# A change to a kernel

A Trainium2 kernel in raw Bass. Each change is traced through the code before it is run; then its result is given, and at the end why.

## The inputs

From the reference program:

~~~python
kernel_name = 'mk_early_fusion_d1_tok_img1024_r4_fcfea9'
~~~

The reference program's inputs, by name, type and shape:

~~~text
x: float32 [32, 3, 96, 96]
txt: float32 [32, 128, 256]
L0_tok_W: float32 [768, 256]
L0_attn_Wq: float32 [256, 256]
L0_attn_bq: float32 [256]
L0_attn_Wk: float32 [256, 256]
L0_attn_bk: float32 [256]
L0_attn_Wv: float32 [256, 256]
L0_attn_bv: float32 [256]
L0_attn_Wo: float32 [256, 256]
L0_attn_bo: float32 [256]
L0_ffn_g_shared: float32 [256]
L0_ffn_W1_s: float32 [2, 256, 1024]
L0_ffn_b1_s: float32 [2, 1024]
L0_ffn_W2_s: float32 [2, 1024, 256]
L0_ffn_b2_s: float32 [2, 256]
L0_ffn_g_routed: float32 [256]
L0_ffn_W1_r: float32 [8, 256, 1024]
L0_ffn_b1_r: float32 [8, 1024]
L0_ffn_W2_r: float32 [8, 1024, 256]
L0_ffn_b2_r: float32 [8, 256]
L0_ffn_centroids: float32 [256, 8]
~~~

## The kernel

This version passes the check below. Parts that the changes do not touch are left out, as marked.

~~~python
import concourse.bass as bass
from concourse import mybir
from contextlib import ExitStack
F32 = mybir.dt.float32
F16 = mybir.dt.float16
BF16 = mybir.dt.bfloat16
I32 = mybir.dt.int32
ACT = mybir.ActivationFunctionType
ALU = mybir.AluOpType
AX = mybir.AxisListType.X
P = 128
BATCH, CHANNELS, IMAGE, PATCH = 32, 3, 96, 16
# ... lines 13 to 19 left out
HEADS, HD = 16, 16
HG = P // HD
# ... lines 22 to 26 left out
def reached(value, n):
    return not isinstance(value, int) or value >= n
# ... lines 29 to 33 left out
def patch_embed(nc, x, W, patches, txt, A, T):
    NT = BATCH * NPATCH // P
    PER = 3
    with ExitStack() as ctx:
# ... lines 38 to 53 left out
        t_done, t_copied, mm_done, h_copied, h_stored = (
            sem("t_done"), sem("t_copied"), sem("mm_done"), sem("h_copied"), sem("h_stored"))
# ... lines 56 to 59 left out
        with nc.Block() as block:
# ... lines 61 to 91 left out
            def _(dve):
# ... lines 93 to 95 left out
                with dve.Fori(0, NT // PER) as r:
                    for u in range(PER):
                        dve.wait_ge(t_done, r * PER + u + 1)
# ... lines 99 to 105 left out
            def _(act):
                for n, y in enumerate(range(1, GRID, 2)):
                    act.wait_ge(plane_in[y], 16)
                    act.activation(dst[:, y], src[:, y], ACT.Copy).then_inc(reordered_a, 1)
                with act.Fori(0, NT // PER) as r:
                    for u in range(PER):
                        act.wait_ge(mm_done, r * PER + u + 1)
                        act.activation(h_out[:, bass.ds(r * PER + u, 1), :].rearrange("p a d -> p (a d)"),
                                       ps[6 + u % 2][:, 0:D], ACT.Copy).then_inc(h_copied, 1)
            @block.tensor
            def _(pe):
                pe.wait_ge(row_in[0], 16)
                pe.wait_ge(tok_w_in, 16)
                for r in range(NT // PER):
                    for u in range(PER):
# ... lines 121 to 127 left out
                        mm.then_inc(t_done, 1)
# ... lines 129 to 134 left out
                            mm = pe.matmul(ps[6 + u % 2][:, 0:D], rowsT[:, u, k * P:(k + 1) * P], w_sb[:, k, :],
                                           start=k == 0, stop=k == FLAT // P - 1)
                        mm.then_inc(mm_done, 1)
def moments_of(dve, stats, mean, squares, gap, sem, count):
    dve.tensor_tensor(gap[:], stats[:, :, 1], stats[:, :, 4], ALU.subtract)
    dve.tensor_tensor(mean[:], stats[:, :, 1], stats[:, :, 4], ALU.add)
    dve.tensor_tensor(squares[:], stats[:, :, 2], stats[:, :, 5], ALU.add).then_inc(sem, 1)
    dve.wait_ge(sem, count + 1)
    dve.tensor_tensor(gap[:], gap[:], gap[:], ALU.mult)
    dve.tensor_scalar(mean[:], mean[:], 0.5, None, ALU.mult).then_inc(sem, 1)
    dve.wait_ge(sem, count + 2)
    dve.scalar_tensor_tensor(squares[:], gap[:], D / 4, squares[:], ALU.mult, ALU.add).then_inc(sem, 1)
    dve.wait_ge(sem, count + 3)
def row_statistics(dve, stats, rows, sem):
    def one(i):
        row = lambda t: t[:, bass.ds(i, 1), :].rearrange("p a d -> p (a d)")
        dve.bn_stats(row(stats), row(rows)).then_inc(sem, 1)
    count = rows.shape[1]
    with dve.Fori(0, count // 4) as i:
        for u in range(4):
            one(4 * i + u)
    for i in range(count // 4 * 4, count):
        one(i)
def attention(nc, A, T, w1s, w2s):
    STEPS = 2 * BATCH
    GD = HG * HD
    PAIRS = HG // 2
    HALF = P // 2
    VW = HD + 1
    HI, LO = 0, 1
    with ExitStack() as ctx:
        sb = lambda n, s, d=F32: ctx.enter_context(nc.sbuf_tensor(n, s, d))
        sem = lambda n: ctx.enter_context(nc.semaphore(n))
        NB = BATCH + 2
        h_text, stats, w_in, b_in, bo = (T[n] for n in ("h_text", "ln_stats", "attn_w_in", "attn_b", "bo"))
        assert h_text.shape[1] == NB
        h_patch = sb("h_patch", [NPATCH, NB, D])
        mean = sb("ln_mean", [P, 2 * NB])
        mean_gap = sb("ln_mean_gap", [P, 2 * NB])
        rstd = sb("ln_rstd", [P, 2 * NB])
        expo = sb("ln_expo", [P, 2 * NB])
        w = sb("attn_w", [P, 4, 2, KD, D], F16)
        big, big_all = sb("attn_big", [P, 7]), sb("attn_big_all", [P, 7])
        power, inv_power = sb("attn_power", [P, 4]), sb("attn_inv_power", [P, 4])
        w_scale, b_scale, back = sb("attn_w_scale", [P, 4]), sb("attn_b_scale", [P, 3]), sb("attn_back", [P, 2])
        head_of = sb("head_of", [P, HG], F16)
        one = sb("attn_one", [P, 2 * KD], F16)
        causal = sb("causal", [P, 4, TEXT], BF16)
        causal_p = sb("causal_p", [P, HG, NPATCH], BF16)
        identb = sb("identb", [P, P], BF16)
        xn = sb("xn", [P, D])
        xn_p = sb("xn_p", [NPATCH, D])
        x = [sb(f"xT{i}", [P, 2, KD, SEQ + 2 * HALF], F16) for i in range(2)]
        qk = [sb(f"qk{i}", [P, 2, 2, SEQ], F16) for i in range(2)]
        kbd = [sb(f"kbd{i}", [P, 2, HG, SEQ], F16) for i in range(2)]
        v_t = [sb(f"v_t{i}", [P, 2, HEADS, VW], F16) for i in range(2)]
        v_p = [sb(f"v_p{i}", [P, 2, HEADS // 2, 2, VW], F16) for i in range(2)]
        e_tt = [sb(f"e_tt{i}", [P, HG, TEXT]) for i in range(2)]
        e_p = [sb(f"e_p{i}", [P, 2, HG, HALF]) for i in range(2)]
        top = sb("top", [P, 2, HG])
        eT_tt = sb("eT_tt", [P, 2, HG, P], F16)
        eT_tp = sb("eT_tp", [P, 2, PAIRS, P], F16)
        eT_pp = sb("eT_pp", [P, 2, PAIRS, NPATCH], F16)
        inv, inv_p = sb("inv", [P, HG]), sb("inv_p", [NPATCH, HG])
        o, o_p = sb("attn_o", [P, D]), sb("attn_o_p", [NPATCH, D])
        oT = sb("attn_oT", [P, 2, KD, SEQ], F16)
        hb = [sb(f"hb{i}", [P, D]) for i in range(2)]
        hb_p = [sb(f"hb_p{i}", [NPATCH, D]) for i in range(2)]
        h2 = [sb(f"h2_{i}", [P, D]) for i in range(2)]
        h2_p = [sb(f"h2_p{i}", [NPATCH, D]) for i in range(2)]
        sc = ctx.enter_context(nc.psum_tensor("at_scores", [P, HG, TEXT], F32))
        sc_p = ctx.enter_context(nc.psum_tensor("at_scores_p", [P, 2, 512], F32))
        turn = [ctx.enter_context(nc.psum_tensor(f"at_turn{i}", [P, 512], F32)) for i in range(2)]
        x_ps, v_ps = (ctx.enter_context(nc.psum_tensor(n, [P, 512], F32)) for n in ("at_x", "at_v"))
        text_out = v_ps[:, 0:2 * HG * VW].rearrange("p (h a c) -> p h a c", h=HG, a=2)
        o_sum = sb("attn_o_sum", [P, HG, HD])
        top_t = sc_p[:, 0, HG * NPATCH:HG * NPATCH + HG]
        w_ps = [sc_p[:, 0], sc_p[:, 1], turn[0][:], turn[1][:]]
        ZROWS = T["xg"].shape[0] // (BATCH // 2)
        assert ZROWS * (BATCH // 2) == T["xg"].shape[0] and ZROWS * D % P == 0
# ... lines 215 to 221 stand in the diff
        with nc.Block() as block:
            @block.sync
            def _(sp):
                sp.dma_start(h_patch[:, 0:BATCH], T["patch_h"].rearrange("(b p) d -> p b d", p=NPATCH)).then_inc(S["rows_in"], 16)
            @block.gpsimd
            def _(g):
                g.memset(h_patch[:, BATCH:], 0.0).then_inc(S["gap_zeroed"], 1)
                g.memset(expo[:], -0.5).then_inc(S["gap_zeroed"], 1)
                g.wait_ge(S["bigs"], 1)
                g.partition_all_reduce(big_all[:], big[:], P, bass.bass_isa.ReduceOp.max).then_inc(S["reduced"], 1)
                def root(n):
                    own = slice(n * NB, (n + 1) * NB)
                    g.wait_ge(S["eps_done"], n + 1)
                    g.tensor_tensor(rstd[:, own], rstd[:, own], expo[:, own], ALU.pow)
                g.wait_ge(S["gap_zeroed"], 2)
                root(0)
                g.memset(zeros[:], 0.0)
                g.memset(causal[:], 0.0)
                g.memset(causal_p[:], 0.0)
                g.memset(head_of[:], 1.0)
                g.memset(one[:], 1.0)
                g.memset(identb[:], 0.0)
                for i in range(2):
                    g.memset(x[i][:], 0.0)
                    g.memset(e_p[i][:], 0.0)
                    g.memset(v_t[i][:, LO], 0.0)
                    g.memset(v_t[i][:, HI], 1.0)
                    last = g.memset(v_p[i][:], 0.0)
                last.then_inc(S["consts_done"], 1)
                g.wait_ge(S["consts_done"], 1)
                g.affine_select(out=causal[:], in_=causal[:], compare_op=ALU.is_ge, fill=MASK,
                                base=0, pattern=[[0, 4], [-1, TEXT]], channel_multiplier=1)
                g.affine_select(out=causal_p[:], in_=causal_p[:], compare_op=ALU.is_ge, fill=MASK,
                                base=0, pattern=[[0, HG], [-1, NPATCH]], channel_multiplier=1)
                g.affine_select(out=identb[:], in_=identb[:], compare_op=ALU.not_equal, fill=1.0,
                                base=0, pattern=[[-1, P]], channel_multiplier=1)
                g.affine_select(out=head_of[:], in_=head_of[:], compare_op=ALU.is_ge, fill=0.0,
                                base=0, pattern=[[-HD, HG]], channel_multiplier=1).then_inc(S["consts_done"], 1)
                g.wait_ge(S["consts_done"], 2)
                g.affine_select(out=head_of[:], in_=head_of[:], compare_op=ALU.is_ge, fill=0.0,
                                base=HD - 1, pattern=[[HD, HG]], channel_multiplier=-1).then_inc(S["consts_done"], 1)
                root(1)
            @block.vector
            def _(dve):
                n_link = [0]
                def link(ins):
                    ins.then_inc(S["chain"], 1)
                    n_link[0] += 1
                    dve.wait_ge(S["chain"], n_link[0])
                def moments(n, count):
                    own = slice(n * NB, (n + 1) * NB)
                    moments_of(dve, stats[:, n], mean[:, own], rstd[:, own], mean_gap[:, own], S["bn_done"], count)
                    dve.tensor_scalar(rstd[:, own], rstd[:, own], 1.0 / D, LN_EPS, ALU.mult, ALU.add).then_inc(S["eps_done"], 1)
                dve.tensor_reduce(big[:, 0:4], w_in[:].rearrange("p n k d -> p n (k d)"), AX, ALU.max, apply_absolute_value=True)
                dve.tensor_reduce(big[:, 4:7], b_in[:], AX, ALU.max, apply_absolute_value=True).then_inc(S["bigs"], 1)
                moments(0, 0)
                dve.wait_ge(S["reduced"], 1)
                link(dve.scalar_tensor_tensor(big_all[:, 0:3], big_all[:, 0:3], float(D), big_all[:, 4:7], ALU.mult, ALU.add))
                dve.tensor_scalar(big_all[:, 0:2], big_all[:, 0:2], 1e-5, None, ALU.max)
                link(dve.tensor_scalar(big_all[:, 2:4], big_all[:, 2:4], 1e-15, None, ALU.max))
                link(dve.tensor_scalar(power[:].bitcast(I32), big_all[:, 0:4].bitcast(I32), 0x7F800000, None, ALU.bitwise_and))
                link(dve.reciprocal(inv_power[:], power[:]))
                dve.tensor_scalar(w_scale[:, 0:3], inv_power[:, 0:3], QKV_SCALE / XA_SCALE, None, ALU.mult)
                dve.tensor_scalar(w_scale[:, 3:4], inv_power[:, 3:4], WO_SCALE, None, ALU.mult)
                dve.tensor_scalar(b_scale[:], inv_power[:, 0:3], QKV_SCALE, None, ALU.mult)
                dve.scalar_tensor_tensor(back[:, 0:1], power[:, 0:1], HD ** -0.5 / QKV_SCALE ** 2, power[:, 1:2], ALU.mult, ALU.mult)
                link(dve.scalar_tensor_tensor(back[:, 1:2], power[:, 2:3], 1 / (QKV_SCALE * WO_SCALE), power[:, 3:4], ALU.mult, ALU.mult))
                link(dve.tensor_tensor(b_in[:], b_in[:], b_scale[:].unsqueeze(2).to_broadcast([P, 3, KD]), ALU.mult))
                dve.wait_ge(S["rows_in"], 16)
                dve.wait_ge(S["gap_zeroed"], 1)
                row_statistics(dve, stats[0:NPATCH, 1], h_patch, S["bn_done"])
                dve.wait_ge(S["bn_done"], 3 + NB)
                moments(1, 3 + NB)
                dve.wait_ge(S["consts_done"], 1)
                for i in range(2):
                    for n in range(2):
                        dve.memset(v_p[i][n * HALF:(n + 1) * HALF, HI, :, n, HD:VW], 1.0)
                for n in range(4):
                    dve.wait_ge(S["w_high"], n + 1)
                    flat = lambda part: w[:, n, part].rearrange("p k d -> p (k d)")
                    dve.scalar_tensor_tensor(flat(LO), w_ps[n], w_scale[:, n:n + 1], flat(HI), ALU.mult, ALU.subtract).then_inc(S["w_low"], 1)
            @block.scalar
            def _(act):
                act.wait_ge(S["chain"], 6)
                for n in range(4):
                    act.wait_ge(S["w_turned"], n + 1)
                    act.activation(w[:, n, HI].rearrange("p k d -> p (k d)"), w_ps[n], ACT.Copy, scale=w_scale[:, n:n + 1]).then_inc(S["w_high"], 1)
# ... lines 309 to 317 left out
        PASSES = ((HI, HI), (HI, LO), (LO, HI))
# ... lines 319 to 338 left out
        def values_of(part, par):
            both = [(v_t[par][:, part, :, 0:HD], v_ps[:, 0:D].rearrange("p (h c) -> p h c", h=HEADS))]
            for n in range(2):
                rows = slice(n * HALF, (n + 1) * HALF)
                src = v_ps[rows, D:2 * D].rearrange("p (j h c) -> p j h c", h=2, c=HD)
                both.append((v_p[par][rows, part, :, n, 0:HD], src[:, :, n, :]))
            return both
        with nc.Block() as block:
            @block.tensor
            def _(pe):
# ... lines 349 to 372 left out
                def turn_text(q, projected):
                    for n in range(2):
# ... lines 375 to 378 left out
                        mm.then_inc(S["t_done"], 1)
                def turn_patches(q):
# ... lines 381 to 383 left out
                    mm.then_inc(S["t_done"], 1)
# ... lines 385 to 388 left out
                    mm.then_inc(S["t_done"], 1)
                def attend_text(par, g):
                    for h in range(HG):
                        pe.matmul(text_out[:, h, :, :], eT_tt[:, HI, h, :], v_t[par][:, :, g * HG + h, :], start=h == 0, stop=False)
                        pe.matmul(text_out[:, h, HI, :], eT_tt[:, LO, h, :], v_t[par][:, HI, g * HG + h, :], start=False, stop=False)
                def attend_patches(par, g):
# ... lines 395 to 398 left out
                    for j in range(PAIRS):
                        pair = slice(2 * j, 2 * j + 2)
                        values = v_p[par][:, :, g * PAIRS + j].rearrange("p a h c -> p h a c")
                        pe.matmul(text_out[:, pair, :, :], eT_tp[:, HI, j, :], values, start=False, stop=False)
                        mm = pe.matmul(text_out[:, pair, HI, :], eT_tp[:, LO, j, :], values[:, :, HI, :], start=False, stop=j == PAIRS - 1)
                    mm.then_inc(S["o_done"], 1)
                def turn_o():
# ... lines 406 to 409 left out
                    mm.then_inc(S["ot_done"], 1)
                def out_project():
# ... lines 412 to 414 left out
                    mm.then_inc(S["wo_done"], 1)
                def patch_scores(s, q):
                    pe.wait_ge(S["kbd_ready"], s + 1)
                    if reached(s, 1):
                        pe.wait_ge(S["shifted"], s)
# ... lines 420 to 422 left out
                    product(out[1], lambda a: qk[q][:, 0, a, 0:P], lambda c: kbd[q][:, c, :, PAT], False).then_inc(S["s_done"], 1)
                def text_scores(q):
                    for heads in QUADS:
                        pe.matmul(sc[:, heads, :], identb[:], causal[:], start=True, stop=False)
                        product(sc[:, heads, :], lambda a: qk[q][:, 0, a, TXT], lambda c: kbd[q][:, c, heads, TXT], False).then_inc(S["s_done"], 1)
                def step(s, b, u, i, live=True):
                    g, a, q = u % 2, s - 2, u % 2
                    lagged = reached(s, 2) and not (isinstance(s, int) and s >= STEPS + 2)
                    if lagged:
                        pe.wait_ge(S["exp_done"], a + 1)
                        turn_text(q, b - 1 if g == 1 and reached(b, 2) else None)
                    if reached(s, 3):
                        pe.wait_ge(S["o_ready"], s - 2)
                    if g == 0 and reached(b, 2):
                        turn_o()
                    if g == 1 and live:
                        pe.wait_ge(S["x_doubled"], b + 1)
                        values((u // 2) % 2)
                    if live:
                        pe.wait_ge(S["x_lo"], b + 1 + g)
                        pe.wait_ge(S["qk_lo"], s + 1)
                        queries_keys((u + 1) // 2 % 2, (u + 1) % 2)
                        patch_scores(s, q)
                    if lagged:
                        pe.wait_ge(S["t_lo"], ROUNDS * a + 2)
                        turn_patches(q)
                    if live:
                        text_scores(q)
                    if lagged:
                        pe.wait_ge(S["t_lo"], ROUNDS * a + 4)
                    if g == 0 and reached(b, 2):
                        pe.wait_ge(S["ot_lo"], b - 1)
                        out_project()
                    if lagged:
                        if g == 0:
                            pe.wait_ge(S["v_lo"], b)
                        elif live:
                            pe.wait_ge(S["v_lo"], b + 1)
                        attend_text((u // 2 + 1) % 2, g)
                        attend_patches((u // 2 + 1) % 2, g)
                    if g == 0 and live:
                        pe.wait_ge(S["qk_lo"], s + 2)
                        turn_xn(b + 1)
                turn_xn(0)
                pe.wait_ge(S["x_lo"], 1)
                queries_keys(0, 0)
                run(pe, step, lambda s, b, u: step(s, b, u, 0, False))
            @block.scalar
            def _(act):
                def turned_high(a, n):
                    act.wait_ge(S["t_done"], ROUNDS * a + n + 1)
                    to, src = turned(HI, n)
                    act.activation(to, src, ACT.Copy, scale=E_SCALE).then_inc(S["t_hi"], 1)
                def exponential(t):
                    return act.activation(t, t, ACT.Exp, scale=back[0:t.shape[0], 0:1])
                def x_high(b, par):
                    act.wait_ge(S["xt_done"], b + 1)
                    act.activation(x[par][:, HI, :, 0:SEQ], x_ps[:, 0:KD * SEQ].rearrange("p (k c) -> p k c", k=KD),
                                   ACT.Copy, scale=XA_SCALE).then_inc(S["x_hi"], 1)
                def qk_high(s, q):
                    act.wait_ge(S["qk_done"], s + 1)
                    for n in range(2):
                        last = act.activation(qk[q][:, n, HI, :], x_ps[:, n * SEQ:(n + 1) * SEQ], ACT.Identity, bias=b_in[:, n, q:q + 1])
                    last.then_inc(S["qk_hi"], 1)
                def step(s, b, u, i, live=True):
                    g, a = u % 2, s - 2
                    lagged = reached(s, 2) and not (isinstance(s, int) and s >= STEPS + 2)
                    if lagged:
                        turned_high(a, 0)
                        turned_high(a, 1)
                    if g == 0 and reached(b, 2):
                        act.wait_ge(S["ot_done"], b - 1)
                        for k in range(KD):
                            last = act.activation(oT[:, HI, k], v_ps[:, k * SEQ:(k + 1) * SEQ], ACT.Identity, bias=b_in[:, 2, k:k + 1])
                        last.then_inc(S["ot_hi"], 1)
                    if g == 1 and live:
                        act.wait_ge(S["v_done"], b + 1)
                        for to, src in values_of(HI, u // 2 % 2):
                            last = act.activation(to, src, ACT.Copy)
                        last.then_inc(S["v_hi"], 1)
                    if live:
                        qk_high(s + 1, (u + 1) % 2)
                    exp = reached(s, 1) and (live or u == 0)
                    if exp:
                        act.wait_ge(S["shifted"], s)
                        exponential(exponents((u + 1) % 2)[0])
                    if lagged:
                        turned_high(a, 2)
                        turned_high(a, 3)
                    if exp:
# ... lines 513 to 518 stand in the diff
                qk_high(0, 0)
                run(act, step, lambda s, b, u: step(s, b, u, 0, False))
            @block.gpsimd
            def _(g):
                def blocks(s, q):
                    g.wait_ge(S["qk_lo"], s + 1)
                    for part in (HI, LO):
                        last = g.tensor_tensor(kbd[q][:, part], qk[q][:, 1, part].unsqueeze(1).to_broadcast([P, HG, SEQ]),
                                               head_of[:].unsqueeze(2).to_broadcast([P, HG, SEQ]), ALU.mult)
                    last.then_inc(S["kbd_ready"], 1)
                def normed(b):
                    row = lambda t: t[:, bass.ds(b, 1), :].rearrange("p a d -> p (a d)")
                    sets = ((xn, h_text, b, P), (xn_p, h_patch, NB + b, NPATCH))
                    for out, src, col, n in sets:
                        last = g.tensor_tensor(out[:], row(src), mean[0:n, bass.ds(col, 1)].to_broadcast([n, D]), ALU.subtract)
                    last.then_inc(S["centred"], 1)
                    g.wait_ge(S["centred"], b + 1)
                    for out, _, col, n in sets:
                        last = g.tensor_tensor(out[:], out[:], rstd[0:n, bass.ds(col, 1)].to_broadcast([n, D]), ALU.mult)
                    last.then_inc(S["xn_ready"], 1)
                def doubled(b, par):
                    g.wait_ge(S["x_lo"], b + 1)
                    t = x[par][:].rearrange("p a k c -> p (a k) c")
                    per = [P, 2 * KD, 2, NPATCH]
                    g.tensor_tensor(t[:, :, SEQ:].rearrange("p a (n c) -> p a n c", n=2)[:, :, :, 0:NPATCH],
                                    t[:, :, PAT].unsqueeze(2).to_broadcast(per),
                                    one[:].unsqueeze(2).unsqueeze(3).to_broadcast(per), ALU.mult).then_inc(S["x_doubled"], 1)
                def step(s, b, u, i):
                    blocks(s + 1, (u + 1) % 2)
                    if u % 2 == 0:
                        doubled(b + 1, (u // 2 + 1) % 2)
                    else:
                        g.wait_ge(S["xt_done"], b + 2)
                        normed(b + 2)
                        if reached(b, 2):
                            g.wait_ge(S["h2_ready"], b - 1)
                        row = lambda t: t[:, bass.ds(b, 1), :].rearrange("p a d -> p (a d)")
                        g.tensor_tensor(hb[u // 2][:], row(h_text), bo[:], ALU.add)
                        g.tensor_tensor(hb_p[u // 2][:], row(h_patch), bo[0:NPATCH], ALU.add).then_inc(S["hb_ready"], 1)
                normed(0)
                doubled(0, 0)
                g.wait_ge(S["xt_done"], 1)
                normed(1)
                blocks(0, 0)
                run(g, step, lambda s, b, u: None)
            @block.vector
            def _(dve):
                def low(to, src, high, factor=None, bias=None):
                    if bias is not None:
                        return dve.scalar_tensor_tensor(to, src, bias, high, ALU.add, ALU.subtract)
                    return dve.scalar_tensor_tensor(to, src, factor, high, ALU.mult, ALU.subtract)
                def turned_low(a, n):
                    dve.wait_ge(S["t_hi"], ROUNDS * a + n + 1)
                    (to, src), (high, _) = turned(LO, n), turned(HI, n)
                    low(to, src, high, E_SCALE).then_inc(S["t_lo"], 1)
                def x_low(b, par):
                    dve.wait_ge(S["x_hi"], b + 1)
                    low(x[par][:, LO, :, 0:SEQ], x_ps[:, 0:KD * SEQ].rearrange("p (k c) -> p k c", k=KD),
                        x[par][:, HI, :, 0:SEQ], XA_SCALE).then_inc(S["x_lo"], 1)
                def qk_low(s, q):
                    dve.wait_ge(S["qk_hi"], s + 1)
                    for n in range(2):
                        last = low(qk[q][:, n, LO, :], x_ps[:, n * SEQ:(n + 1) * SEQ], qk[q][:, n, HI, :], bias=b_in[:, n, q:q + 1])
                    last.then_inc(S["qk_lo"], 1)
                by_patches = sc_p[:, :, 0:HG * NPATCH].rearrange("p r (h k) -> p r h k", h=HG)
                def largest_patches(s):
                    dve.wait_ge(S["s_done"], 3 * s + 1)
                    dve.tensor_reduce(top[:], by_patches, AX, ALU.max)
                def largest_text(s):
                    for n, heads in enumerate(QUADS):
                        dve.wait_ge(S["s_done"], 3 * s + 2 + n)
                        last = dve.tensor_reduce(top_t[:, heads], sc[:, heads, :], AX, ALU.max)
                    last.then_inc(S["maxed"], 1)
                    dve.wait_ge(S["maxed"], 2 * s + 1)
                    dve.tensor_tensor(top[:, 0], top[:, 0], top_t, ALU.max).then_inc(S["maxed"], 1)
                def shift(s, q):
                    dve.wait_ge(S["maxed"], 2 * s + 2)
                    dve.tensor_tensor(e_tt[q][:], sc[:], top[:, 0].unsqueeze(2).to_broadcast([P, HG, TEXT]), ALU.subtract)
                    dve.tensor_tensor(e_p[q][:, :, :, 0:NPATCH], by_patches, top[:].unsqueeze(3).to_broadcast([P, 2, HG, NPATCH]),
                                      ALU.subtract).then_inc(S["shifted"], 1)
                def divide(a, g):
                    dve.wait_ge(S["o_done"], a + 1)
                    patch_out = v_ps[0:NPATCH, 2 * HG * VW:3 * HG * VW].rearrange("p (h c) -> p h c", c=VW)
# ... lines 602 to 611 stand in the diff
                    last.then_inc(S["o_ready"], 1)
                def residual(b, par, old):
                    dve.wait_ge(S["wo_done"], b + 1)
                    dve.wait_ge(S["hb_ready"], b + 1)
                    if reached(old, 1):
                        dve.wait_ge(h2_stored[par], 32 * old)
                    dve.scalar_tensor_tensor(h2[par][:], turn[1][:, 0:D], back[:, 1:2], hb[par][:], ALU.mult, ALU.add)
                    dve.scalar_tensor_tensor(h2_p[par][:], turn[1][0:NPATCH, D:2 * D], back[0:NPATCH, 1:2], hb_p[par][:],
                                             ALU.mult, ALU.add).then_inc(S["h2_ready"], 1)
                def step(s, b, u, i, live=True):
                    g, a = u % 2, s - 2
                    lagged = reached(s, 2) and not (isinstance(s, int) and s >= STEPS + 2)
                    if reached(s, 1) and (live or u == 0):
                        shift(s - 1, (u + 1) % 2)
                    if lagged:
                        turned_low(a, 0)
                        turned_low(a, 1)
                    if g == 1 and live:
                        dve.wait_ge(S["v_hi"], b + 1)
                        for (to, src), (high, _) in zip(values_of(LO, u // 2 % 2), values_of(HI, u // 2 % 2)):
                            last = dve.tensor_tensor(to, src, high, ALU.subtract)
                        last.then_inc(S["v_lo"], 1)
                    if g == 0 and reached(b, 2):
                        dve.wait_ge(S["ot_hi"], b - 1)
                        for k in range(KD):
                            last = low(oT[:, LO, k], v_ps[:, k * SEQ:(k + 1) * SEQ], oT[:, HI, k], bias=b_in[:, 2, k:k + 1])
                        last.then_inc(S["ot_lo"], 1)
                    if live:
                        qk_low(s + 1, (u + 1) % 2)
                        largest_patches(s)
                    if lagged:
                        turned_low(a, 2)
                        turned_low(a, 3)
                    if live:
                        largest_text(s)
                    if g == 0 and reached(b, 2):
                        residual(b - 2, u // 2 % 2, i - 1)
                    if lagged:
                        divide(a, g)
                    if g == 0 and live:
                        x_low(b + 1, (u // 2 + 1) % 2)
                x_low(0, 0)
                qk_low(0, 0)
                run(dve, step, lambda s, b, u: step(s, b, u, BATCH // 2, False))
            @block.sync
            def _(sp):
                shared_and_zeros(sp, A, T, w1s, w2s, zeros, S["shared_in"], S["rest_zeroed"])
                with sp.Fori(0, BATCH // 2) as i:
                    sp.dma_start(T["xg"][bass.ds(i * ZROWS, ZROWS), :].rearrange("r d -> (r d)").rearrange("(p q) -> p q", p=P), zeros[:]).then_inc(S["zeroed"], 16)
                    for par in range(2):
                        b = 2 * i + par
                        sp.wait_ge(S["h2_ready"], b + 1)
                        sp.dma_start(T["h2"][bass.ds(b * SEQ + NPATCH, TEXT), :], h2[par][:]).then_inc(h2_stored[par], 16)
                        sp.dma_start(T["h2"][bass.ds(b * SEQ, NPATCH), :], h2_p[par][:]).then_inc(h2_stored[par], 16)
                for par in range(2):
                    sp.wait_ge(h2_stored[par], 16 * BATCH)
                sp.wait_ge(S["zeroed"], 16 * (BATCH // 2))
                sp.wait_ge(S["rest_zeroed"], 32)
                sp.wait_ge(S["shared_in"], 16 * 2 * SHARED)
def shared_and_zeros(sp, A, T, w1, w2, zeros, shared_in, rest_zeroed):
    for e in range(SHARED):
        sp.dma_start(w1[:, e].rearrange("p n k c -> p (n k c)").bitcast(F32).rearrange("p (k c) -> p k c", k=KD),
                     A["W1_s"][e].rearrange("(k p) c -> p k c", p=P)).then_inc(shared_in, 16)
        sp.dma_start(w2[:, e].rearrange("p n j d -> p (n j d)").bitcast(F32).rearrange("p (j d) -> p j d", j=HJ),
                     A["W2_s"][e].rearrange("(j p) d -> p j d", p=P)).then_inc(shared_in, 16)
    for name in ("xn", "base"):
        rest = T[name][TOKENS:, :]
        sp.dma_start(rest.rearrange("(p q) d -> p (q d)", p=P), zeros[:, 0:rest.shape[0] * D // P]).then_inc(rest_zeroed, 16)
EXPERTS, SHARED, TOP = 8, 2, 2
HID = 1024
HJ = HID // P
TILE = 256
BLK = TILE // P
NT = (TOP * TOKENS + EXPERTS * (TILE - 1)) // TILE
GROUPS = -(-TOKENS // TILE)
RMS_EPS = 1.1920929e-07
X_SCALE = 1024.0
def router(nc, A, T, w1s, w2s):
    with ExitStack() as ctx:
        sb = lambda n, s, d=F32: ctx.enter_context(nc.sbuf_tensor(n, s, d))
# ... lines 692 to 708 left out
        before, ones = sb("r_before", [P, P]), sb("r_ones", [P, P])
# ... lines 710 to 725 left out
        S = {n: ctx.enter_context(nc.semaphore(n)) for n in names}
        xn_stored = [ctx.enter_context(nc.semaphore(f"xn_stored{i}")) for i in range(RING)]
        with nc.Block() as block:
# ... lines 729 to 774 left out
            def _(pe):
# ... lines 776 to 779 left out
                def turn(t, v):
                    u = v % 2
                    pe.wait_ge(S["xn_ready"], t + 1)
                    if reached(t, 2):
# ... lines 784 to 787 left out
                def logits(t, u):
                    pe.wait_ge(S["xT_ready"], t + 1)
                    if reached(t, 2):
# ... lines 791 to 811 left out
            def _(act):
# ... lines 813 to 817 left out
                def turned(t, u):
                    act.wait_ge(S["turned"], t + 1)
                    act.activation(xT[u][:].rearrange("p k c -> p (k c)"), ps[u][:, 0:D], ACT.Copy).then_inc(S["xT_ready"], 1)
                def scaled(t, u):
                    act.wait_ge(S["logits_done"], t + 1)
                    act.activation(rest[:, bass.ds(t, 1), :].rearrange("p a e -> p (a e)"), ps[2 + u][:, 0:EXPERTS],
                                   ACT.Copy, scale=inv_r[:, bass.ds(t, 1)]).then_inc(S["scaled"], 1)
# ... lines 825 to 945 left out
class Weights:
# ... lines 947 to 958 left out
        self.S = {n: ctx.enter_context(nc.semaphore(n + which)) for n in
                  "gain_in topped chain bigs reduced scaled staged hi_done lo_done".split()}
# ... lines 961 to 965 left out
    def load(self, sp, e, second):
        for part in range(self.PARTS):
# ... lines 968 to 973 left out
            elif reached(e, 1):
# ... lines 975 to 999 left out
        S, top, big, count = self.S, self.top, self.big, self.count
# ... lines 1001 to 1008 left out
        S, big_all, power, scale = self.S, self.big_all, self.power, self.scale
# ... lines 1010 to 1031 left out
    def stage(self, act, e):
        if e == 0:
            act.wait_ge(self.S["scaled"], 1)
        for part in range(self.PARTS):
            _, factor, _ = self.halves(e, part)
            act.activation(self.raw[e * self.PARTS + part][:], whole(self.w1, self.w2, e, part), ACT.Copy, scale=factor).then_inc(self.S["staged"], 1)
    def high(self, act, e, part):
        src, factor, to = self.halves(e, part)
        if self.held:
            act.wait_ge(self.S["staged"], self.PARTS * (e + 1))
            act.activation(to(0), self.raw[e * self.PARTS + part][:], ACT.Copy).then_inc(self.S["hi_done"], 1)
# ... lines 1043 to 1046 left out
        act.activation(to(0), src, ACT.Copy, scale=factor).then_inc(self.S["hi_done"], 1)
# ... lines 1048 to 1058 left out
def experts(nc, A, T, w1s, w2s, w1r, w2r, out):
    HI, LO = 0, 1
# ... lines 1061 to 1079 left out
    with ExitStack() as ctx:
# ... lines 1081 to 1100 left out
        S = {n: sem(n) for n in ("row_in base_in b2_in x_turned xh_ready xl_ready h_done gelu_done h_ready staged "
                                 "y_done y_ready stored first_added added").split()}
# ... lines 1103 to 1113 left out
        with nc.Block() as block:
# ... lines 1115 to 1218 left out
            def _(pe):
# ... lines 1220 to 1225 left out
                def up(n, t, w1_at, cols=TILE):
                    pe.wait_ge(S["xl_ready"], t + 1)
                    for p in range(4):
                        if reached(n, 1):
                            pe.wait_ge(S["gelu_done"], 4 * n + p - 3)
                        for j2 in range(2):
                            o = pair[p][:, j2, 0:cols]
                            col = slice((2 * p + j2) * P, (2 * p + j2 + 1) * P)
                            for k in range(KD):
                                pe.matmul(o, w1_at(HI, k, col), xh[:, k, 0:cols], start=k == 0, stop=False)
                                pe.matmul(o, w1_at(HI, k, col), xl[:, k, 0:cols], start=False, stop=False)
                                mm = pe.matmul(o, w1_at(LO, k, col), xh[:, k, 0:cols], start=False, stop=k == KD - 1)
                        mm.then_inc(S["h_done"], 1)
                def down(n, q, t, w2_at, first, last, count=BLK):
                    pe.wait_ge(S["h_ready"], 4 * n + 4)
                    if first and reached(t, 1):
                        pe.wait_ge(S["y_ready"], t)
                    for j in range(HJ):
                        for b in range(count):
                            o, col = y_ps[:, b, :], slice(b * P, (b + 1) * P)
                            pe.matmul(o, hh[q][:, j, col], w2_at(HI, j), start=first and j == 0 and b == 0, stop=False)
                            pe.matmul(o, hh[q][:, j, col], w2_at(LO, j), start=False, stop=False)
# ... lines 1248 to 1270 left out
                def shared_tile(t, n):
                    for u in range(SHARED):
                        shared_unit(n + u, u, t, (lambda: last_shared(n - 1, t - 1)) if reached(t, 1) else None)
# ... lines 1274 to 1299 left out
            def _(act):
                def split(t):
                    act.wait_ge(S["x_turned"], t + 1)
                    act.activation(xh[:].rearrange("p k c -> p (k c)"), t_ps[:].rearrange("p k c -> p (k c)"), ACT.Copy, scale=X_SCALE).then_inc(S["xh_ready"], 1)
                def gelus(n, bias_of, scale, cols=TILE):
                    for p in range(4):
                        act.wait_ge(S["h_done"], 4 * n + p + 1)
                        if reached(n, 1) or p >= 2:
# ... lines 1308 to 1342 left out
            def _(dve):
# ... lines 1344 to 1390 left out
                def shared_tile(t, n, extra=None):
                    for u in range(SHARED):
# ... lines 1393 to 1395 left out
                        elif reached(t, 1):
# ... lines 1397 to 1541 left out
~~~

## The check

Each version is built for the chip and then run in the instruction-level simulator with its race detector on. The run must end, and the outputs must be finite and agree with the reference within bounds. A version can fail by a data race, a semaphore race, a deadlock, NaN or inf, wrong values, a read of memory that it has not written, or a refusal by the build. The simulator fills memory that was never written with NaN and refuses most reads of bytes that still belong to an earlier tile.

## Change 1, to the kernel above

~~~diff
--- before.py
+++ after.py
@@ -215,7 +215,7 @@
         zeros = sb("attn_zeros", [P, ZROWS * D // P])
         names = ("rows_in gap_zeroed centred zeroed rest_zeroed shared_in w_turned w_high w_low bn_done eps_done consts_done "
                  "bigs reduced chain xn_ready xt_done x_hi x_lo x_doubled qk_done qk_hi qk_lo kbd_ready v_done v_hi v_lo "
-                 "s_done maxed shifted exp_done t_done t_hi t_lo o_done inverted o_ready ot_done ot_hi ot_lo wo_done "
+                 "s_done maxed shifted exp_done t_done t_hi t_lo o_done o_low inverted o_ready ot_done ot_hi ot_lo wo_done "
                  "hb_ready h2_ready").split()
         S = {n: sem(n) for n in names}
         h2_stored = [sem(f"h2_stored{i}") for i in range(2)]
@@ -513,6 +513,11 @@
                         for t in exponents((u + 1) % 2)[1:]:
                             last = exponential(t)
                         last.then_inc(S["exp_done"], 1)
+                    if lagged:
+                        act.wait_ge(S["o_done"], a + 1)
+                        if reached(a, 1):
+                            act.wait_ge(S["o_ready"], a)
+                        act.activation(o_sum[:], text_out[:, :, LO, 0:HD], ACT.Copy).then_inc(S["o_low"], 1)
                     if g == 0 and live:
                         x_high(b + 1, (u // 2 + 1) % 2)
                 x_high(0, 0)
@@ -602,10 +607,9 @@
                     sets = ((o, inv, o_sum[:], P), (o_p, inv_p, patch_out[:, :, 0:HD], NPATCH))
                     dve.reciprocal(inv[:], text_out[:, :, HI, HD])
                     dve.reciprocal(inv_p[:], patch_out[:, :, HD])
-                    dve.tensor_copy(o_sum[:], text_out[:, :, LO, 0:HD]).then_inc(S["inverted"], 1)
-                    dve.wait_ge(S["inverted"], 2 * a + 1)
+                    dve.wait_ge(S["o_low"], a + 1)
                     dve.tensor_tensor(o_sum[:], text_out[:, :, HI, 0:HD], o_sum[:], ALU.add).then_inc(S["inverted"], 1)
-                    dve.wait_ge(S["inverted"], 2 * a + 2)
+                    dve.wait_ge(S["inverted"], a + 1)
                     for out, r, src, n in sets:
                         last = dve.tensor_tensor(out[:, g * GD:(g + 1) * GD].rearrange("p (h c) -> p h c", h=HG), src,
                                                  r[:].unsqueeze(2).to_broadcast([n, HG, HD]), ALU.mult)
~~~

### Trace

1. The hunks, in order.
- Hunk 1 adds the semaphore name `o_low` to `names`.
- Hunk 2 adds to ScalarE's `step`, when `lagged`, a wait on `o_done`, a wait on `o_ready` when `reached(a, 1)`, and an activation from `text_out[:, :, LO, 0:HD]` (in `v_ps`) to `o_sum`, incrementing `o_low`.
- Hunk 3 removes VectorE's `tensor_copy` into `o_sum` and its `inverted` increment, waits on `o_low` at `a + 1`, and halves the `inverted` count.

2. Hunk 1: is `o_low` created and used consistently? `S = {n: sem(n) for n in names}` creates it. ScalarE adds 1 per lagged step, and VectorE waits for `a + 1` in `divide`, which is called under the same `lagged`. With a = 0, one increment meets 1; with a = 10, the eleventh meets 11; with a = STEPS - 1 = 63, the 64th meets 64. At s = STEPS + 2 = 66 both sides are unlagged. Only ScalarE increments it. The count closes.

3. Hunk 2, operands. The source is a [128, 8, 16] fp32 PSUM view and the destination `o_sum` is [P, HG, HD] fp32 in SBUF. ScalarE may read PSUM and write SBUF. `text_out` uses 2·8·17 = 272 columns, and `patch_out` uses columns 272 to 407 of the same [P, 512] fp32 tensor, which is one 2 KiB bank. The LO columns are written by `attend_text` and `attend_patches` before `mm.then_inc(S["o_done"], 1)`. Operands and data are sound.

4. Can the new ScalarE wait deadlock? Before attending in step s, TensorE needs `t_lo` at 4a+4 (if ROUNDS is 4), `ot_lo`, and `v_lo`. The ScalarE producers `turned_high(a, 3)`, `ot_hi` and `v_hi` all precede the added block in its step. `exp_done` is also incremented before the block. `x_high(b + 1, …)` follows it, but `turn_xn(b + 1)` on TensorE follows attending too, so its `xt_done` comes later anyway. VectorE's `divide` waits for `o_low`, while ScalarE waits only for `o_ready >= a`, which comes from the previous divide. For a = 0 that wait is skipped; for a = 1 it needs the divide of a = 0; for a = 63 it needs 63. No cycle appears. The body of `run` is left out.

5. Is `o_sum` overwritten too early? The last reader in divide a-1 is the multiply loop, and `last.then_inc(S["o_ready"], 1)` follows it. The sets put `o` before `o_p`, so the `o_sum` read is not on the incrementing instruction itself, but it precedes it on VectorE's in-order queue. ScalarE waits for `o_ready >= a`. That closes the write-after-read.

6. Hunk 3, `inverted`: one increment per divide, then `wait_ge(S["inverted"], a + 1)`. At a = 0 that is 1, at a = 63 it is 64. The wait follows the add, which comes after both reciprocals in the queue, so `inv`, `inv_p` and `o_sum` precede the multiplies. The values are unchanged: HI plus a copy of LO.

7. Does TensorE rewrite `v_ps` under the new read? In step s+1 it waits `pe.wait_ge(S["o_ready"], s - 2)` with s advanced, so for a + 1. Divide a passes `o_low` at a + 1 before that, hence the ScalarE read is finished. This closes.

8. Who else touches the `v_ps` bank while ScalarE reads it? ScalarE is released by `act.wait_ge(S["o_done"], a + 1)`. VectorE is released by `dve.wait_ge(S["o_done"], a + 1)` and goes straight to `dve.reciprocal(inv[:], text_out[:, :, HI, HD])`, then the `patch_out` reciprocal. The wait on `o_low` comes only after both. Nothing makes the ScalarE read wait for the reciprocals: its other wait, `o_ready >= a`, concerns the previous divide. At a = 0 both engines need only `o_done >= 1`; at a = 10 both need 11.

9. Are two reads harmless? The Trainium skill's PSUM page says ScalarE and VectorE in one bank and quadrant at once raise `PSUM_COLLISION`, reads against reads included, disjoint columns too. Here both cover all four quadrants of one bank. The printed pairs elsewhere are serialised: `qk_low` waits `qk_hi`, the low values wait `v_hi`, `ot_lo` waits `ot_hi`, each incremented after the last ScalarE read. The removed `tensor_copy` was on VectorE, in queue with the reciprocals, so the old divide had no such pair.

10. Does the overlap really occur? On g = 1 steps VectorE runs `largest_text` and then `divide`, and both engines can be parked on the same `o_done` value. The simultaneous release is plausible in nearly every step. The later add is covered by `o_low`; only the reciprocals are exposed.

11. Counts, data flow and deadlock order hold. The one fault is the unordered ScalarE read against VectorE's reciprocals in the `v_ps` bank, from the first lagged step. The forecast is a PSUM bank conflict, reported as a data race; the remaining doubt is whether the check flags two reads.

Verdict before the run: it fails with a data race (chance of passing: 30 in 100).

### Result

The version failed with a data race.

~~~text
PsumBankConflict: PSUM bank conflict (core 0): Activation READ(at_v) and the earlier DVE READ(at_v) both use PSUM bank 7, partitions 0-31, and nothing orders them: the earlier instruction is DVE instruction #159 and engine Activation is only synchronized with DVE instructions through #154.
Prior Instruction I-2588 : DVE Reciprocal out=[dt.float32@inv_p_set:[[8, 36], [1, 8]]] in=[dt.float32@at_v_set+288:[[512, 36], [17, 8]]] 
Current Instruction I-2019 : ACT Activation wait:S[o_done]>=1 out=[dt.float32@attn_o_sum_set:[[128, 128], [1, 128]]] in=[dt.float32@at_v_set+17:[[512, 128], [34, 8], [1, 16]], 0, 1, 0] func=ActivationFunctionType.Copy  update:S[o_low]++1
~~~

## Trying a fix

Steps 8 and 9 found this fault. The DVE Reciprocal of `at_v+288` is the one on `patch_out[:, :, HD]`, DVE instruction #159; the Activation of `at_v+17` is the added LO copy. Its `o_done` wait covers DVE only through #154, so bank 7 has two unordered readers. A repair must order them; waiting for `o_low` before both reciprocals does so.

~~~diff
--- before.py
+++ after.py
@@ -606,7 +606,7 @@
                     patch_out = v_ps[0:NPATCH, 2 * HG * VW:3 * HG * VW].rearrange("p (h c) -> p h c", c=VW)
                     sets = ((o, inv, o_sum[:], P), (o_p, inv_p, patch_out[:, :, 0:HD], NPATCH))
+                    dve.wait_ge(S["o_low"], a + 1)
                     dve.reciprocal(inv[:], text_out[:, :, HI, HD])
                     dve.reciprocal(inv_p[:], patch_out[:, :, HD])
-                    dve.wait_ge(S["o_low"], a + 1)
                     dve.tensor_tensor(o_sum[:], text_out[:, :, HI, 0:HD], o_sum[:], ALU.add).then_inc(S["inverted"], 1)
                     dve.wait_ge(S["inverted"], a + 1)
~~~

Every read of `v_ps` in `divide` now follows the ScalarE copy, and the next copy waits for `o_ready` from the previous divide. No count changes. The wait moves past only two reciprocals, on which ScalarE's `o_low` increment does not depend, so no new cycle arises. The `inverted` increment still follows both reciprocals. What remains is a second fault hidden behind the first, likely only in the left-out body of `run`. Chance of passing: 92 in 100.

The patched version passed the check.

The run confirms that the patched version passes the whole check, with no second fault behind the first; it was not run on a chip. The patch cures the fault and keeps the copy on ScalarE. It gives up the overlap of that copy with the two reciprocals, which is the overlap that has to go. The add already waited for `o_low`.

## Why change 1 failed

The deciding rule comes from the message and the Trainium skill's PSUM page alike: two engines on one bank and quadrant need an order, even for two reads of disjoint columns. In the kernel before the change the copy was a VectorE `tensor_copy` queued behind the reciprocals, so one engine made all these reads.

On a chip the harm comes when the accesses overlap: the page reports `PSUM_COLLISION` and wrong data for a ScalarE read against a VectorE read. This kernel on a chip: not run.

The trace in hindsight. The forecast was right, and steps 8 and 9 decided it.

Step 9's "both cover all four quadrants of one bank" holds for the activation and the `inv` reciprocal; the `inv_p` reciprocal that the message names reads 36 partitions, hence two quadrants. The clash in those two is enough.

The recounts hold: 2·8·17 = 272 columns, `patch_out` at 272 to 407, 64 lagged steps, `inverted` at 1 and 64. Step 4 assumed ROUNDS is 4 and rested on the left-out body of `run`; the pass of the patched version settles that the new waits do not deadlock in the simulator. The message shows that the order is missing, not how often the reads overlap, so step 10's "nearly every step" stays an estimate.

To carry over. When a PSUM access moves from one engine to another, check every access that the other engines make to that bank and quadrant, including reads of other columns, and see that waits order each of them either before or after the moved access.
